# A change to a kernel

A Trainium2 kernel in raw Bass. Each change is traced through the code before it is run; then its result is given, and at the end why.

## The inputs

From the reference program:

~~~python
kernel_name = 'mk_metaformer_d2_conv_nchw512_r4_37a0b8'
~~~

The reference program's inputs, by name, type and shape:

~~~text
x: float32 [16, 128, 32, 32]
L0_conv_conv_w: float32 [128, 8, 3, 3]
L0_conv_bn1_gamma: float32 [128]
L0_conv_bn1_beta: float32 [128]
L0_conv_bn2_gamma: float32 [128]
L0_conv_bn2_beta: float32 [128]
L0_conv_prelu_a: float32 [128]
L0_ffn_W_router: float32 [128, 8]
L0_ffn_W1: float32 [8, 128, 512]
L0_ffn_b1: float32 [8, 512]
L0_ffn_W2: float32 [8, 512, 128]
L0_ffn_b2: float32 [8, 128]
L1_conv_w_v: float32 [16, 16, 8]
L1_conv_w1: float32 [8, 16, 8]
L1_conv_gn_gamma: float32 [64]
L1_conv_gn_beta: float32 [64]
L1_conv_w2: float32 [9, 8]
L1_conv_b2: float32 [9]
L1_ffn_gate_w: float32 [16, 128]
L1_ffn_gate_b: float32 [16]
L1_ffn_w1: float32 [16, 128, 64]
L1_ffn_w3: float32 [16, 128, 64]
L1_ffn_w2: float32 [16, 64, 128]
~~~

## The kernel

This version passes the check below. Parts that the changes do not touch are left out, as marked.

~~~python
from collections import namedtuple
from contextlib import ExitStack, contextmanager
import numpy as np
import concourse.bass as bass
from concourse import mybir
from concourse.alu_op_type import AluOpType as ALU
ACT = mybir.ActivationFunctionType
AX = mybir.AxisListType
F32, F16, BF16 = mybir.dt.float32, mybir.dt.float16, mybir.dt.bfloat16
I32, U32 = mybir.dt.int32, mybir.dt.uint32
IMAGES, C, SIDE = 16, 128, 32
PIX = SIDE * SIDE
TOKENS = IMAGES * PIX
HALF = 512
P = 128
TILES = TOKENS // P
FLIGHT = 4
# ... lines 18 to 21 left out
E0, H0 = 8, 512
# ... lines 23 to 28 left out
FIELD = 256
RING, OUTS, LANDINGS = 8, 8, 4
# ... lines 31 to 38 left out
BLOCK = 512
BT, BLOCKS = BLOCK // P, TOKENS // BLOCK
# ... lines 41 to 48 left out
WCOLS = 4 * H0 + C
EPS_C, EPS = 1e-6, 1e-5
REGION = TOKENS + SLOT
UNITS, UNIT_TILES = TOKENS // HALF, HALF // P
SPAN_UNITS = (2, 2, 2, 3, 3, 4, 4, 4, 4, 4)
SPANS, SPAN = len(SPAN_UNITS), max(SPAN_UNITS) * UNIT_TILES
SPAN_FIRST = [sum(SPAN_UNITS[:c]) for c in range(SPANS)]
SPAN_OF = [c for c in range(SPANS) for _ in range(SPAN_UNITS[c])]
ROW_UNITS, SENT_SETS = 12, 5
EARLY = 6
FIRST_TILES = sum(SPAN_UNITS[:EARLY + 1]) * UNIT_TILES + PAIRS
TABLES_AT, BIAS_AT, ROWS_AT = 25, 24, 27
BASE_AT = {8 + 2 * e: e for e in range(E0)}
# ... lines 62 to 64 left out
PAIR_LIST = [(a, b) for a in range(E0) for b in range(a + 1, E0)]
# ... lines 66 to 74 left out
def wait_apart(engine, sem, value, passed):
    engine.wait_ge(sem, value)
# ... lines 77 to 79 left out
def setup_constants(nc, env, a):
    with ExitStack() as ctx:
# ... lines 82 to 92 left out
        def _(dve):
# ... lines 94 to 97 left out
            dve.memset(env.eps[:, 0:1], EPS_C).then_inc(cast, 1)
            dve.memset(env.eps[:, 1:2], EPS).then_inc(cast, 1)
            dve.memset(env.eps[:, 2:3], 0.0).then_inc(cast, 1)
            dve.memset(env.ones32[:, :], 1.0).then_inc(cast, 1)
            dve.wait_ge(cast, 7)
def chain(engine, sem):
    count = [0]
    def link(instruction):
        count[0] += 1
        instruction.then_inc(sem, 1)
        engine.wait_ge(sem, count[0])
    return link
def phase_norm0(nc, env, a):
    X, Y = env.X, env.Y
    with ExitStack() as ctx:
        sem = lambda n: ctx.enter_context(nc.semaphore(n))
        loaded = [sem(f"n0_loaded{q}") for q in range(2)]
        cent_ready, sq_ready, var_ready = sem("n0_cent_ready"), sem("n0_sq_ready"), sem("n0_var_ready")
        ln_ready, rstd_ready, norm_free = sem("n0_ln_ready"), sem("n0_rstd_ready"), sem("n0_norm_free")
        zeroed, stats = sem("n0_zeroed"), sem("n0_stats")
        sq = [ctx.enter_context(nc.sbuf_tensor(f"n0_sq{k}", [P, HALF], F32)) for k in range(FLIGHT)]
        rs = [ctx.enter_context(nc.sbuf_tensor(f"n0_rs{k}", [P, HALF], F32)) for k in range(FLIGHT)]
        bank = lambda i: env.psum[i // 2][:, i % 2 * HALF:(i % 2 + 1) * HALF]
        cent, var = [bank(k) for k in range(FLIGHT)], [bank(FLIGHT + k) for k in range(FLIGHT)]
# ... lines 122 to 144 left out
        def _(pe):
# ... lines 146 to 149 left out
            def unit(i, k, last):
                pe.wait_ge(sq_ready, i * FLIGHT + k + 1)
                pe.matmul(var[k], env.avg[:, :], sq[k][:, :], start=True, stop=True).then_inc(var_ready, 1)
# ... lines 153 to 160 left out
        def _(act):
            def square(n, k):
                act.wait_ge(cent_ready, n + 1)
                act.activation(sq[k][:, :], cent[k], ACT.Square).then_inc(sq_ready, 1)
            def unit(i, k, last):
# ... lines 166 to 169 left out
                act.activation(rs[k][:, :], var[k], ACT.Ln, bias=env.eps[:, 0:1], scale=1.0).then_inc(ln_ready, 1)
                act.wait_ge(ln_ready, n + 1)
                act.activation(rs[k][:, :], rs[k][:, :], ACT.Exp, scale=-0.5).then_inc(rstd_ready, 1)
# ... lines 173 to 177 left out
        def _(dve):
            dve.sem_inc(norm_free, FLIGHT)
            def unit(i, k, last):
                n = i * FLIGHT + k
                dve.wait_ge(rstd_ready, n + 1)
# ... lines 183 to 187 left out
def phase_conv(nc, env, a):
    Y, CONV, par = env.Y, env.CONV, env.par
    with ExitStack() as ctx:
        sem = lambda n: ctx.enter_context(nc.semaphore(n))
        sb = lambda n, s, d=F32: ctx.enter_context(nc.sbuf_tensor(n, s, d))
        w_loaded, w_sign, w_spread, w_turned, w_ready = (sem(f"cv_w_{x}") for x in ("loaded", "sign", "spread", "turned", "ready"))
        var1, rs1, coef1, border = sem("cv_var1"), sem("cv_rs1"), sem("cv_coef1"), sem("cv_border")
        sign_ready, conv_ready, evac_free, stats, steps, asteps = (sem(f"cv_{x}") for x in
            ("sign_ready", "conv_ready", "evac_free", "stats", "steps", "asteps"))
        var2, rs2 = sem("cv_var2"), sem("cv_rs2")
# ... lines 198 to 214 left out
        def _(dve):
# ... lines 216 to 218 left out
            for k in range(TAPS):
                dve.tensor_tensor(
                    spread[:, k, :].rearrange("p (g i) -> p g i", i=GROUP_IN),
                    sg[:, :].rearrange("p (i k) -> p k i", k=TAPS)[:, k:k + 1, :].broadcast_to([P, C // GROUP_IN, GROUP_IN]),
                    env.mask_group[:, :].unsqueeze(2).broadcast_to([P, C // GROUP_IN, GROUP_IN]),
# ... lines 224 to 227 left out
            dve.tensor_tensor(B1, b1, tmp, ALU.subtract).then_inc(coef1, 1)
# ... lines 229 to 237 left out
            link(dve.tensor_scalar(dev[:, :], cw[:, :], wmean, None, ALU.subtract))
# ... lines 239 to 257 left out
            link(dve.tensor_tensor(B2, b2, tmp, ALU.subtract))
        @block.scalar
        def _(act):
# ... lines 261 to 266 left out
            link(act.activation(lnv1, vari1, ACT.Ln, bias=env.eps[:, 1:2], scale=1.0))
            act.activation(rstd1, lnv1, ACT.Exp, scale=-0.5).then_inc(rs1, 1)
            act.wait_ge(coef1, 1)
            act.wait_ge(border, 2)
            def sign(n, q):
                act.wait_ge(evac_free, n + 1)
                act.activation(padded[q][:, 1:1 + SIDE, 1:1 + SIDE],
                               image(Y, n).rearrange("p (h w) -> p h w", w=SIDE), ACT.Sign, bias=B1, scale=A1)\
                   .then_inc(sign_ready, 1)
            def evacuate(n, q):
                act.wait_ge(conv_ready, n + 1)
                act.activation(image(CONV, n), env.psum[2 + q][:, :], ACT.Copy).then_inc(evac_free, 1)
# ... lines 279 to 287 left out
            link(act.activation(wln, wss, ACT.Ln, scale=1.0 / (GROUP_IN * TAPS - 1)))
            act.activation(wrs, wln, ACT.Exp, scale=-0.5).then_inc(rs1, 1)
            act.wait_ge(var2, 1)
            link(act.activation(lnv2, sv, ACT.Ln, bias=env.eps[:, 1:2], scale=1.0))
            act.activation(rstd2, lnv2, ACT.Exp, scale=-0.5).then_inc(rs2, 1)
# ... lines 293 to 317 left out
def experts0(nc, env, ctx, tables, weights_ready, early_rows, all_rows, pad, turn_later, take_later):
    W, Y = env.weights, env.Y
    sem = lambda n: ctx.enter_context(nc.semaphore(n))
    taken = [0]
    def view(cols, dtype=F32):
        size = cols if dtype in (F32, U32) else cols // 2
        first, taken[0] = taken[0], taken[0] + size
        part = Y[:, first:first + size]
        return part if dtype is F32 else part.bitcast(dtype)
    landed = [sem(f"m0_landed{k}") for k in range(RING // 2)]
    rows_ready, turned, x_ready, xl_ready = sem("m0_rows_ready"), sem("m0_turned"), sem("m0_x_ready"), sem("m0_xl_ready")
    h_ready, hi_ready, h_split, y_ready = ([sem(f"m0_{n}{e}") for e in range(2)] for n in ("h_ready", "hi_ready", "h_split", "y_ready"))
    part_ready, out_ready, result_free = (sem(f"m0_{n}") for n in ("part_ready", "out_ready", "result_free"))
    stored, ready = [sem(f"m0_stored{k}") for k in range(LANDINGS)], sem("m0_ready")
# ... lines 332 to 342 left out
    at = lambda i: bass.ds(i % RING, 1)
    gate = lambda i, g: rows[:, at(i), C + g:C + g + 1].rearrange("p k c -> p (k c)")
    count = lambda engine, k, low, high: engine.value_load(env.totals[0:1, k:k + 1], min_val=low, max_val=high)
    def experts_sync(sp):
        def group(j, pads, base=0):
            def announce(k):
                sp.wait_ge(landed[k % (RING // 2)], j * 32 + (16 if k < RING // 2 else 32))
                sp.sem_inc(rows_ready, 1)
# ... lines 351 to 375 left out
        pool.indirect_dma_start(env.yt, bass.IndirectOffsetOnAxis(ap=token[:, k:k + 1], axis=0), result[:, k, :], None,
                                bounds_check=TOKENS - 1, oob_is_err=False).then_inc(stored[k % LANDINGS], 16)
# ... lines 378 to 392 left out
    def experts_tensor(pe):
        def turn_rows(i):
            pe.wait_ge(rows_ready, i + 1)
            pe.wait_ge(x_ready, i + 1)
            pe.wait_ge(xl_ready, i + 1)
            for part_ in range(2):
                mm = pe.matmul(turn[part_],
                               halves[:, at(i), part_ * C:(part_ + 1) * C].rearrange("p k c -> p (k c)"), idh[:, :], start=True, stop=True)
            mm.then_inc(turned, 1)
        def up(i, e, expert):
            w = W[:, expert * WCOLS:(expert + 1) * WCOLS]
            pe.wait_ge(x_ready, i + 2)
            for m in range(KM):
# ... lines 406 to 408 left out
                high, low = w[:, m * P:(m + 1) * P], w[:, H0 + m * P:H0 + (m + 1) * P]
                pe.matmul(out, high, xh, start=True, stop=False)
                pe.matmul(out, low, xh, start=False, stop=False)
# ... lines 412 to 416 left out
        def down(i, e, expert):
# ... lines 418 to 423 left out
            for k in range(KM):
                cols = slice(k * P, (k + 1) * P)
                high, low = w[:, 2 * H0 + k * P:2 * H0 + (k + 1) * P], w[:, 3 * H0 + k * P:3 * H0 + (k + 1) * P]
                pe.matmul(y[e], hh[e][:, cols], high, start=(k == 0), stop=False)
                pe.matmul(y[e], hh[e][:, cols], low, start=False, stop=False)
# ... lines 429 to 447 left out
        for entry in range(ENTRIES):
# ... lines 449 to 451 left out
            if entry % 2 == 0:
                word = pe.value_load(env.words[0:1, entry // 2:entry // 2 + 1], min_val=0, max_val=FIELD ** 3 - 1)
                first, final = word % FIELD, word // FIELD % FIELD
            else:
                first, final = word // FIELD % FIELD + 1, word // FIELD ** 2
            with maybe_loop(pe, first, final) as i:
                tile(i, pair, pair)
            tile(final, pair, following)
    def experts_scalar(act):
        def take(i):
            act.wait_ge(turned, i + 1)
            if not isinstance(i, int) or i > 0:
                act.wait_ge(h_ready[1], i * 2)
            act.activation(xh[0:C - 1, :], turn[0][0:C - 1, :], ACT.Copy).then_inc(x_ready, 1)
# ... lines 466 to 478 left out
        def tile(i):
# ... lines 480 to 482 left out
            act.activation(part[:, :], y[0], ACT.Copy, scale=gate(i, 0)).then_inc(part_ready, 1)
# ... lines 484 to 501 left out
    def experts_vector(dve):
        def take(i):
            dve.wait_ge(turned, i + 1)
# ... lines 505 to 507 left out
        def low(i, e, h):
            cols = part_cols[h]
            dve.wait_ge(hi_ready[e], i * 2 + h + 1)
            dve.scalar_tensor_tensor(hl[e][:, cols], hidden[e][h], 0.0, hh[e][:, cols], ALU.max, ALU.subtract).then_inc(h_split[e], 1)
        take(0)
        take_later(dve)
        for e in range(2):
            for h in range(2):
                low(0, e, h)
        take(1)
        def tile(i):
            low(i + 1, 0, 0)
            take(i + 2)
            low(i + 1, 0, 1)
            low(i + 1, 1, 0)
            low(i + 1, 1, 1)
# ... lines 524 to 536 left out
        with dve.Fori(early, total) as i:
            tile(i)
        for k in range(OUTS - 1):
            i = total + k
            dve.wait_ge(result_free, i + 1)
            dve.tensor_scalar(token[:, bass.ds(i % OUTS, 1)], env.lane, 0.0, float(TOKENS), ALU.mult, ALU.add).then_inc(out_ready, 1)
    return Programs(experts_sync, send, experts_gpsimd, experts_tensor, experts_scalar, prepare, experts_vector, result_free)
def phase_tokens0(nc, env, a):
    X, Y, CONV, par, W = env.X, env.Y, env.CONV, env.par, env.weights
    with ExitStack() as ctx:
        sem = lambda n: ctx.enter_context(nc.semaphore(n))
# ... lines 548 to 555 stand in the diff
        sent, padded = [sem(f"d0_sent{k}") for k in range(SENT_SETS)], [sem(f"d0_padded{k}") for k in range(2)]
        tables = sem("r0_tables")
        w_loaded, based, high, low = sem("w0_loaded"), sem("w0_based"), sem("w0_high"), sem("w0_low")
        wr, both = sb("t0_wr", [P, E0]), sb("t0_both", [P, C + E0])
        mix_u, mix_r = sb("t0_mix_u", [P, P]), sb("t0_mix_r", [P, P])
        edge = sb("t0_edge", [P, 2])
# ... lines 562 to 568 stand in the diff
        v = {k: sb(f"r0_{k}", [P, SPAN])[:, :] for k in
             ("top1", "top2", "rev1", "rev2", "gap", "ex", "g1", "g2", "swap", "hi", "lo", "pid", "rank")}
        spent = [k[:, :, :].rearrange("p t e -> p (t e)") for k in (l, hit, l2)]
        named = Y[:, E0 * H0 - 2 * P:E0 * H0]
        at = [0]
        def cut(n):
            at[0] += n
            return named[:, at[0] - n:at[0]]
        tiles1, cum1, first1, work = (cut(PAIRS) for _ in range(4))
        from0, later, base2, from2 = cut(PAIRS + 1), cut(LATER + 1), cut(LATER), cut(LATER + 1)
        lane2, eights, table, inside = cut(1), cut(1), cut(2), cut(1)
        cum2, first2, delta2 = spent[0][:, 0:LATER + 1], spent[1][:, 0:LATER], spent[2][:, 0:LATER]
        whole1, whole2, whole8 = work.bitcast(I32), spent[0][:, LATER + 1:LATER + 1 + PAIRS].bitcast(I32), eights.bitcast(I32)
        words2, ends = spent[1][0:1, LATER:LATER + PAIRS // 2], Y[0:1, E0 * H0 - 3 * P:E0 * H0 - 3 * P + PAIRS].bitcast(I32)
        last_row = Y[:, 0:E0 * H0]
        raw = Y[:, E0 * H0:E0 * 3 * H0].rearrange("p (e n) -> p e n", e=E0)
        rest0 = E0 * 3 * H0
        b2, rest = (Y[0:E0, rest0 + k * C:rest0 + (k + 1) * C] for k in range(2))
        parts = [Y[0:E0, rest0 + (4 + k) * C // 2:rest0 + (5 + k) * C // 2].bitcast(BF16) for k in range(3)]
        biasrow = W[:, :].rearrange("p (e n) -> p e n", n=WCOLS)[:, :, 4 * H0:4 * H0 + C].bitcast(BF16)
        halves = rows[:, :, :].rearrange("p t c -> p (t c)").bitcast(F16).rearrange("p (t c) -> p t c", t=ROW_UNITS * UNIT_TILES)
        mixture = [env.psum[0][:, k * HALF:(k + 1) * HALF] for k in range(2)]
        turned = env.psum[1:3]
        prefix, spare = env.psum[3][:, 0:(SPAN + 1) * PAIRS], env.psum[3][:, HALF:PIX]
        A2, B2, alpha = par[:, 7:8], par[:, 8:9], par[:, 4:5]
        rest_alpha, bias = edge[:, 0:1], edge[:, 1:2]
        half = lambda buf, n: buf[:, n * HALF:(n + 1) * HALF]
        place = lambda j: j // 2 * HALF + j % 2 * (C + E0)
        tiles_of = lambda n: turned[n % 2][:, :].rearrange("p (b q) -> p b q", b=2)[:, :, 0:2 * (C + E0)]\
            .rearrange("p b (s c) -> p b s c", s=2)
        by_bank = lambda ap: ap.rearrange("p (b s) c -> p b s c", b=2)
        block = ctx.enter_context(nc.Block())
        def rows_of(n):
            first = n % ROW_UNITS * UNIT_TILES
            return halves[:, first:first + UNIT_TILES, :]
        def tiles_in(c):
            return SPAN_UNITS[c] * UNIT_TILES
        def span_rows(c):
            first = SPAN_FIRST[c] % ROW_UNITS * UNIT_TILES
            return rows[:, first:first + tiles_in(c), :]
        def slots_of(c):
            return slice(SPAN_FIRST[c] * UNIT_TILES, SPAN_FIRST[c] * UNIT_TILES + tiles_in(c))
        def sent_by(c):
            return sum(tiles_in(k) for k in range(c % SENT_SETS, c + 1, SENT_SETS)) * 16
        def rows_free(engine, c):
            for n in range(SPAN_FIRST[c], SPAN_FIRST[c] + SPAN_UNITS[c]):
                if n >= ROW_UNITS and (n == SPAN_FIRST[c] or SPAN_OF[n - ROW_UNITS] != SPAN_OF[n - 1 - ROW_UNITS]):
                    earlier = SPAN_OF[n - ROW_UNITS]
                    engine.wait_ge(sent[earlier % SENT_SETS], sent_by(earlier))
        def step_at(n, long_step, short_step):
            done = [c for c in range(SPANS) if SPAN_FIRST[c] + SPAN_UNITS[c] - 1 + (long_step if SPAN_UNITS[c] == 4 else short_step) == n]
# ... lines 620 to 633 left out
        def weights_ready(pe):
            pe.wait_ge(low, 2 * E0)
            pe.wait_ge(w_loaded, 16 * (E0 + 5))
        def turn_later(pe):
            pe.wait_ge(counted, 3)
            pe.transpose(turned[1][0:1, HALF:HALF + P], table[:, 1:2], env.idf[:, :]).then_inc(counted, 1)
        def take_later(dve):
            dve.wait_ge(counted, 4)
            dve.tensor_scalar(env.row_table[:, P:2 * P], turned[1][0:1, HALF:HALF + P], float(SLOT), None, ALU.mult).then_inc(tables, 1)
        experts = experts0(nc, env, ctx, tables, weights_ready, early_rows, all_rows, pad, turn_later, take_later)
        @block.sync
        def _(sp):
            sp.dma_start(wr[:, :], a["w_router"]).then_inc(wr_loaded, 16)
            sp.dma_start(env.xg[0:SLOT, :], env.zero[:, :]).then_inc(padded[0], 16)
            sp.wait_ge(sum_ready, E0 * H0 // HALF)
            sp.dma_start(last_row, a["w1_last"]).then_inc(w_loaded, 16)
            for e in range(E0):
                sp.wait_ge(sum_ready, E0 * H0 // HALF + (e + 1) * 2 * H0 // HALF)
# ... lines 652 to 654 left out
            sp.wait_ge(w_loaded, 16 * (E0 + 1))
            sp.dma_start(b2, a["b2"].rearrange("o (e c) -> (o e) c", e=E0)).then_inc(w_loaded, 16)
            sp.wait_ge(based, E0 + 1)
            for k in range(3):
                sp.wait_ge(w_loaded, 16 * (E0 + 2 + k))
# ... lines 660 to 662 left out
        def _(pe):
            pe.wait_ge(wr_loaded, 16)
            pe.matmul(spare[:, 0:E0], env.cen[:, :], wr[:, :], start=True, stop=True).then_inc(wr_turned, 1)
# ... lines 666 to 674 left out
            def turn(n):
                pe.wait_ge(x_ready, n + 1)
                if n >= 2:
                    pe.wait_ge(taken, n - 1)
                for j in range(UNIT_TILES):
                    at = n * HALF + j * P
                    mm = pe.matmul(turned[n % 2][:, place(j):place(j) + C + E0], X[:, at:at + P], both[:, :], start=True, stop=True)
                mm.then_inc(rows_ready, 1)
            def ranks(c, part):
                m = tiles_in(c)
                if part == 0:
                    pe.wait_ge(summed, c + 1)
                    pe.matmul(prefix[:, 0:(m + 1) * PAIRS], env.idf[:, :], seen[:, :].unsqueeze(1).broadcast_to([P, m + 1, PAIRS]),
# ... lines 688 to 690 left out
                for t in range(0, 6) if part == 0 else range(6, m):
                    mm = pe.matmul(prefix[:, (t + 1) * PAIRS:(m + 1) * PAIRS], env.ones16[:, :],
                                   hot[:, t:t + 1, :].broadcast_to([P, m - t, PAIRS]), start=False, stop=(t == m - 1))
# ... lines 694 to 712 left out
        def _(act):
            act.preload_act_table_set("natural_log_exp_and_others")
            act.wait_ge(coef, 1)
            def positive(n):
                act.wait_ge(sum_ready, n + 1)
                if n >= 2:
                    act.wait_ge(mixed, n - 1)
                act.activation(r[n % 2][:, :], u[n % 2][:, :], ACT.Relu, bias=B2, scale=1.0).then_inc(relu_ready, 1)
            def keep(n):
                act.wait_ge(mixed, n + 1)
                act.activation(half(X, n), mixture[n % 2], ACT.Identity, bias=bias, scale=1.0).then_inc(x_ready, 1)
            def square(n):
                act.wait_ge(rows_ready, n + 1)
# ... lines 726 to 745 stand in the diff
                act.activation(v["ex"][:, 0:m], v["gap"][:, 0:m], ACT.Exp).then_inc(exp_ready, 1)
            def round_weights(e):
                act.wait_ge(based, e + 1)
                act.wait_ge(sum_ready, min(UNITS, -(-(e + 1) * WCOLS // HALF)))
                at = e * WCOLS
                act.activation(W[:, at:at + H0], raw[:, e, 0:H0], ACT.Copy, scale=WSCALE).then_inc(high, 1)
                act.activation(W[:, at + 2 * H0:at + 3 * H0], raw[:, e, H0:2 * H0], ACT.Copy, scale=WSCALE).then_inc(high, 1)
            positive(0)
            positive(1)
            keep(0)
            for n in range(UNITS):
# ... lines 757 to 769 left out
        @block.vector
        def _(dve):
            link = chain(dve, steps)
            dve.memset(seen[:, :], 0.0).then_inc(summed, 1)
            dve.tensor_scalar(mix_u[:, :], env.idf[:, :], alpha, None, ALU.mult).then_inc(mats_ready, 1)
            link(dve.tensor_scalar(rest_alpha, alpha, -1.0, 1.0, ALU.mult, ALU.add))
            dve.tensor_scalar(mix_r[:, :], env.idf[:, :], rest_alpha, None, ALU.mult).then_inc(mats_ready, 1)
            dve.tensor_tensor(bias, alpha, B2, ALU.mult).then_inc(coef, 1)
            def residual(n):
                if n >= 2:
                    dve.wait_ge(mixed, n - 1)
# ... lines 781 to 791 stand in the diff
            taken_for = lambda c: (SPAN_FIRST[c] + SPAN_UNITS[c])
            def views(c):
                m = tiles_in(c)
                return {k: x[:, 0:m] for k, x in v.items()}, l[:, 0:m, :], hit[:, 0:m, :], l2[:, 0:m, :], hot[:, 0:m, :], m
            def choose(c):
                w, ls, hs, l2s, _, m = views(c)
                dve.wait_ge(taken, taken_for(c))
                link(dve.tensor_reduce(w["top1"], ls, AX.X, ALU.max))
                link(dve.tensor_tensor(hs, ls, over_e(w["top1"]), ALU.is_equal))
                link(dve.tensor_tensor(hs, hs, rev(m), ALU.mult))
                link(dve.tensor_reduce(w["rev1"], hs, AX.X, ALU.max))
# ... lines 803 to 805 left out
                dve.tensor_tensor(w["gap"], w["top2"], w["top1"], ALU.subtract).then_inc(gap_ready, 1)
            def pair(c):
# ... lines 808 to 813 left out
                dve.tensor_tensor(w["hi"], w["lo"], w["hi"], ALU.subtract)
                link(dve.tensor_scalar(w["pid"], w["lo"], -1.0, float(E0), ALU.mult, ALU.add))
                link(dve.scalar_tensor_tensor(w["pid"], w["lo"], float(E0 - 1), w["pid"], ALU.add, ALU.mult))
# ... lines 817 to 819 left out
                dve.tensor_tensor(hots, w["pid"].unsqueeze(2).broadcast_to([P, m, PAIRS]),
                                  env.pair_no.unsqueeze(1).broadcast_to([P, m, PAIRS]), ALU.is_equal).then_inc(hot_ready, 1)
            def share(c):
# ... lines 823 to 830 left out
                link(dve.tensor_tensor(w["lo"], w["g1"], w["g2"], ALU.subtract))
                link(dve.tensor_tensor(w["swap"], w["swap"], w["lo"], ALU.mult))
                dve.tensor_tensor(tail(0), w["g2"], w["swap"], ALU.add)
                link(dve.tensor_tensor(tail(1), w["g1"], w["swap"], ALU.subtract))
# ... lines 835 to 845 left out
            def base(e):
                dve.wait_ge(w_loaded, 16 * (e + 2))
                dve.tensor_tensor(raw[:, e, 0:H0], raw[:, e, 0:H0], last_row[:, e * H0:(e + 1) * H0], ALU.subtract).then_inc(based, 1)
            def low_weights(e):
                at = e * WCOLS
                dve.wait_ge(high, 2 * e + 2)
                for k in range(2):
                    dve.scalar_tensor_tensor(W[:, at + (2 * k + 1) * H0:at + (2 * k + 2) * H0], raw[:, e, k * H0:(k + 1) * H0], WSCALE,
                                             W[:, at + 2 * k * H0:at + (2 * k + 1) * H0], ALU.mult, ALU.subtract).then_inc(low, 1)
            def bias_parts():
                dve.wait_ge(w_loaded, 16 * (E0 + 2))
                link(dve.tensor_scalar(b2, b2, WSCALE ** 2, None, ALU.mult))
                link(dve.tensor_copy(parts[0], b2))
                link(dve.tensor_tensor(rest, b2, parts[0], ALU.subtract))
                link(dve.tensor_copy(parts[1], rest))
                link(dve.tensor_tensor(rest, rest, parts[1], ALU.subtract))
                link(dve.tensor_copy(parts[2], rest))
            def counts_to_words(words, cums, tiles, out):
                two = lambda x: x[0:1, :].rearrange("p (a b) -> p a b", b=2)
                link(dve.scalar_tensor_tensor(words, two(cums)[:, :, 0], float(FIELD + 1), two(tiles)[:, :, 0], ALU.mult, ALU.subtract))
                link(dve.scalar_tensor_tensor(words, two(cums)[:, :, 1], float(FIELD ** 2), words, ALU.mult, ALU.add))
                link(dve.tensor_scalar(out, words, -float(FIELD ** 2 + FIELD), None, ALU.add))
            def first_tables():
# ... lines 869 to 874 left out
                link(dve.tensor_tensor_scan(cum1, tiles1, env.eps[:, 2:3].broadcast_to([P, PAIRS]), 0.0, ALU.add, ALU.add))
                dve.tensor_copy(env.totals[:, 1:2], cum1[0:1, PAIRS - 1:PAIRS])
                counts_to_words(work[0:1, 0:PAIRS // 2], cum1, tiles1, env.words[:, 0:PAIRS // 2])
                dve.tensor_tensor(first1, cum1, tiles1, ALU.subtract)
                link(dve.scalar_tensor_tensor(from0[:, 1:], seen_early[:, :], float(SLOT), env.pair_no, ALU.is_ge, ALU.mult))
                link(dve.tensor_scalar(base2[:, 0:8], from0[:, 1 + PAIRS - 8:], float(REGION // SLOT), None, ALU.mult))
                link(dve.scalar_tensor_tensor(from0[:, 1:], from0[:, 1:], float(REGION // SLOT), first1, ALU.mult, ALU.subtract))
                link(dve.tensor_tensor(work, from0[:, 1:], from0[:, 0:PAIRS], ALU.subtract))
# ... lines 883 to 894 left out
            def later_tables():
# ... lines 896 to 900 left out
                link(dve.tensor_tensor(later[:, 9:], later[:, 9:], full[:, :], ALU.subtract))
                link(dve.tensor_scalar(later[:, 9:], later[:, 9:], 1.0, None, ALU.max))
                link(dve.tensor_tensor_scan(cum2, later, env.eps[:, 2:3].broadcast_to([P, LATER + 1]), 0.0, ALU.add, ALU.add))
# ... lines 904 to 907 left out
                link(dve.tensor_tensor(first2, cum2[:, 1:], later[:, 1:], ALU.subtract))
                link(dve.tensor_tensor(from2[:, 1:], base2, first2, ALU.subtract))
                link(dve.tensor_tensor(delta2, from2[:, 1:], from2[:, 0:LATER], ALU.subtract))
# ... lines 911 to 916 left out
            dve.tensor_copy(both[:, C:C + E0], spare[:, 0:E0]).then_inc(mats_ready, 1)
# ... lines 918 to 945 left out
            choose(SPANS - 1)
            pair(SPANS - 1)
            share(SPANS - 1)
            route(SPANS - 1)
            later_tables()
            experts.vector(dve)
        @block.gpsimd
        def _(pool):
            pool.sem_inc(experts.result_free, OUTS)
            def scatter(c, t):
                at = SPAN_FIRST[c] * UNIT_TILES + t
                pool.indirect_dma_start(env.xg, bass.IndirectOffsetOnAxis(ap=env.slot[:, at:at + 1], axis=0),
                                        span_rows(c)[:, t, :], None).then_inc(sent[c % SENT_SETS], 16)
            def known(c):
                pool.wait_ge(normed, SPAN_FIRST[c] + SPAN_UNITS[c])
                wait_apart(pool, routed, c + 1, env.passed)
            def keep_pace(c, t):
                unit = SPAN_FIRST[c] + SPAN_UNITS[c] - 1 + (4 if SPAN_UNITS[c] == 4 else 2) + t // 4
                if unit < UNITS and t % 4 == 0:
                    pool.wait_ge(sq_ready, unit * UNIT_TILES + 1)
                if unit + 1 < UNITS and t % 4 == 2:
                    pool.wait_ge(x_ready, unit + 2)
            for c in range(SPANS - 2):
                known(c)
                for t in range(tiles_in(c)):
                    keep_pace(c, t)
                    scatter(c, t)
            known(SPANS - 2)
            rest = [(c, t) for c in (SPANS - 2, SPANS - 1) for t in range(tiles_in(c))]
# ... lines 975 to 982 left out
def phase_involution(nc, env, a, out):
    X, par = env.X, env.par
    with ExitStack() as ctx:
        names = ("gathered0 gathered1 turned x_added cent_ready sq_ready var_ready ln_ready rstd_ready y_ready t_ready v_ready "
                 "padded_ready e2_ready group_ready group_taken gvar_ready gln_ready grstd_ready gain_ready coef_ready "
                 "tf_ready relu_ready split_ready tap_ready product_ready summed pool_summed pool_joined own_joined w_loaded w_ready border sent").split()
        S = {n: ctx.enter_context(nc.semaphore(f"iv_{n}")) for n in names}
        sb = lambda n, s, d=F32: ctx.enter_context(nc.sbuf_tensor(f"iv_{n}", s, d))
# ... lines 991 to 994 left out
        sq, rs, y = (sb(n, [P, PIX]) for n in ("sq", "rs", "y"))
# ... lines 996 to 1022 left out
        def _(sp):
# ... lines 1024 to 1026 left out
            def reload(n, q):
                sp.wait_ge(S["turned"], n * 2 + 2)
# ... lines 1029 to 1049 left out
        def _(pool):
# ... lines 1051 to 1058 left out
            pool.tensor_tensor(wb[0:64, :, :], w2[0:64, :, :], wa[0:64, :, :], ALU.subtract).then_inc(S["w_ready"], 1)
# ... lines 1060 to 1085 left out
        def _(pe):
            def turn(n, q, h):
# ... lines 1088 to 1095 left out
                mm.then_inc(S["turned"], 1)
# ... lines 1097 to 1101 left out
            def variance(n, h):
                pe.wait_ge(S["sq_ready"], n * 2 + h + 1)
                pe.wait_ge(S["split_ready"], n + 1)
                pe.matmul(D[0][:, halves[h]], env.avg[:, :], sq[:, halves[h]], start=True, stop=True).then_inc(S["var_ready"], 1)
# ... lines 1106 to 1132 left out
            def body(n, q, ahead):
                first = isinstance(n, int) and n == 0
                tap(n, q, 0)
                if first:
# ... lines 1137 to 1144 left out
                if not first:
# ... lines 1146 to 1149 left out
                if not first:
# ... lines 1151 to 1179 left out
        def _(act):
            act.preload_act_table_set("natural_log_exp_and_others")
            def square(n, h):
                act.wait_ge(S["cent_ready"], n * 2 + h + 1)
                act.activation(sq[:, halves[h]], cent[h], ACT.Square).then_inc(S["sq_ready"], 1)
            def rstd(n, h):
# ... lines 1186 to 1188 left out
                act.activation(part, D[0][:, halves[h]], ACT.Ln, bias=env.eps[:, 0:1], scale=1.0).then_inc(S["ln_ready"], 1)
                act.wait_ge(S["ln_ready"], j)
                act.activation(part, part, ACT.Exp, scale=-0.5).then_inc(S["rstd_ready"], 1)
            def values(n, q):
                if not isinstance(n, int) or n > 0:
                    act.wait_ge(S["product_ready"], n * TAPS - TAPS + 2)
                for h in range(2):
                    act.wait_ge(S["v_ready"], n * 2 + h + 1)
                    act.activation(xv[q][:, 1 + 16 * h:17 + 16 * h, 1:1 + SIDE], D[1][:, halves[h]].rearrange("p (h w) -> p h w", w=SIDE),
                                   ACT.Copy).then_inc(S["padded_ready"], 1)
            def moments(n):
                act.wait_ge(S["t_ready"], n + 1)
                act.activation(unread[0][:, :], D[0][:, :], ACT.Copy, scale=1.0 / PIX, accum_out=t[:, 0:1]).then_inc(S["e2_ready"], 1)
                act.activation(unread[1][:, :], D[0][:, :], ACT.Square, scale=PIX ** -0.5, accum_out=t[:, 1:2]).then_inc(S["e2_ready"], 1)
            def coefficients(n):
                act.wait_ge(S["group_ready"], n + 1)
                act.activation(t[:, 4:6], D[1][:, 0:2], ACT.Copy, scale=-1.0).then_inc(S["group_taken"], 1)
                act.wait_ge(S["group_taken"], n + 1)
                act.activation(t[:, 7:8], t[:, 4:5], ACT.Identity, bias=t[:, 5:6], scale=t[:, 4:5]).then_inc(S["gvar_ready"], 1)
                act.wait_ge(S["gvar_ready"], n + 1)
                act.activation(t[:, 8:9], t[:, 7:8], ACT.Ln, bias=env.eps[:, 1:2], scale=-1.0).then_inc(S["gln_ready"], 1)
                act.wait_ge(S["gln_ready"], n + 1)
                act.activation(t[:, 9:10], t[:, 8:9], ACT.Exp, scale=-0.5).then_inc(S["grstd_ready"], 1)
                act.wait_ge(S["grstd_ready"], n + 1)
                act.activation(t[:, 10:11], t[:, 9:10], ACT.Copy, scale=gn[:, 0:1]).then_inc(S["gain_ready"], 1)
                act.wait_ge(S["gain_ready"], n + 1)
                act.activation(t[:, 11:12], t[:, 4:5], ACT.Identity, bias=gn[:, 1:2], scale=t[:, 10:11]).then_inc(S["coef_ready"], 1)
            def relu(n, q):
                act.wait_ge(S["coef_ready"], n + 1)
                act.activation(D[0][:, :], D[0][:, :], ACT.Relu, bias=t[:, 11:12], scale=t[:, 10:11]).then_inc(S["tf_ready"], 1)
                act.wait_ge(S["tf_ready"], n + 1)
                act.activation(ct[q][:, :], D[0][:, :], ACT.Copy).then_inc(S["relu_ready"], 1)
            def norm(n):
                for h in range(2):
                    square(n, h)
                for h in range(2):
                    rstd(n, h)
# ... lines 1226 to 1243 left out
        def _(dve):
# ... lines 1245 to 1247 left out
            def add_x(n, h):
                dve.wait_ge(S["turned"], n * 2 + h + 1)
                dve.tensor_tensor(half(X, n, h), D[1][:, 0:HALF], half(X, n, h), ALU.add).then_inc(S["x_added"], 1)
            def norm(n, h):
                dve.wait_ge(S["rstd_ready"], n * 2 + h + 1)
# ... lines 1253 to 1255 left out
            def split(n, q):
                dve.wait_ge(S["relu_ready"], n + 1)
                dve.tensor_tensor(ct[q][64:128, :], D[0][64:128, :], ct[q][64:128, :], ALU.subtract).then_inc(S["split_ready"], 1)
# ... lines 1259 to 1277 left out
            def body(n, q, ahead):
                first = isinstance(n, int) and n == 0
                for k in range(TAPS):
                    product(n, q, k)
                    if first and k < 2:
# ... lines 1283 to 1303 left out
def phase_gate1(nc, env, a):
    X, XN, WT = env.X, env.XN, env.WT
    with ExitStack() as ctx:
        names = ("gate_loaded w_loaded w_ready cleared cent_ready sq_ready var_ready ln_ready rs_ready xn_ready kept logits_ready ex_ready "
                 "sel_ready rank_ready ranked wp_ready w_turned wt_ready steps ends_ready decided").split()
        S = {n: ctx.enter_context(nc.semaphore(f"g1_{n}")) for n in names}
        sb = lambda n, s, d=F32: ctx.enter_context(nc.sbuf_tensor(f"g1_{n}", s, d))
        gate_w, gate_b, before_mask = sb("gate_w", [P, E1]), sb("gate_b", [P, E1]), sb("before_mask", [P, G1, G1])
        sq, rs, xs = ([sb(f"{n}{q}", [P, BLOCK]) for q in range(2)] for n in ("sq", "rs", "xs"))
# ... lines 1313 to 1316 left out
        place, keep = sb("place", [P, BT, G1]), sb("keep", [P, BT, G1])
        sel = sb("sel", [P, BT, G1], BF16)
        total, taken, room, need = sb("total", [P, BT]), sb("taken", [P, G1]), sb("room", [P, G1]), sb("need", [P, G1])
# ... lines 1320 to 1322 left out
        cent, var, logits = ([env.psum[i][:, q * HALF:(q + 1) * HALF] for q in range(2)] for i in range(3))
        rank = env.psum[3][:, 0:BT * G1].rearrange("p (s g) -> p s g", g=G1)
        tot, turned = env.psum[3][:, BT * G1:BT * G1 + G1], env.psum[3][:, HALF:PIX]
        loads = [(gate_w[:, :], a["gate_w"]), (gate_b[:, :], a["gate_b"].broadcast_to([P, E1])),
                 (before_mask[:, :, :], a["k_before"].broadcast_to([P, G1, G1]))]
# ... lines 1328 to 1332 left out
        def blocks(engine, body, last=None):
# ... lines 1334 to 1354 left out
        def _(pe):
# ... lines 1356 to 1358 left out
            def variance(n, q):
                pe.wait_ge(S["sq_ready"], n + 1)
                pe.matmul(var[q], env.avg[:, :], sq[q][:, :], start=True, stop=True).then_inc(S["var_ready"], 1)
# ... lines 1362 to 1368 left out
            def ranks(n):
                pe.wait_ge(S["sel_ready"], n + 1)
                pe.wait_ge(S["ranked"], n + 2)
                pe.matmul(rank, env.idf[:, :], taken[:, :].unsqueeze(1).broadcast_to([P, BT, G1]), start=True, stop=False)
# ... lines 1373 to 1379 left out
            def turn_weights(n):
                pe.wait_ge(S["wp_ready"], n + 1)
                pe.wait_ge(S["wt_ready"], n + 1)
                for s in range(BT):
                    mm = pe.matmul(turned[:, s * P:(s + 1) * P], parts[:, s, :], env.idb[:, :], start=True, stop=True)
# ... lines 1385 to 1398 left out
        def _(act):
# ... lines 1400 to 1403 left out
            def norm(n, q):
                act.wait_ge(S["cent_ready"], n + 1)
                act.activation(sq[q][:, :], cent[q], ACT.Square).then_inc(S["sq_ready"], 1)
                act.wait_ge(S["var_ready"], n + 1)
                act.activation(rs[q][:, :], var[q], ACT.Ln, bias=env.eps[:, 1:2], scale=1.0).then_inc(S["ln_ready"], 1)
                act.wait_ge(S["ln_ready"], n + 1)
                act.activation(rs[q][:, :], rs[q][:, :], ACT.Exp, scale=-0.5).then_inc(S["rs_ready"], 1)
                act.wait_ge(S["xn_ready"], n + 3)
                act.activation(cols(XN, n % BLOCKS), xs[q][:, :], ACT.Copy).then_inc(S["kept"], 1)
                act.wait_ge(S["logits_ready"], n + 1)
                act.wait_ge(S["ranked"], n + 1)
                act.activation(scores[q][:, :, :, :].rearrange("p s g e -> p (s g e)"), logits[q][:, 0:BT * E1], ACT.Exp, scale=-1.0)\
                    .then_inc(S["ex_ready"], 1)
            def take_weights(n):
                act.wait_ge(S["w_turned"], n + 2)
                act.activation(cols(WT, n), turned, ACT.Copy).then_inc(S["wt_ready"], 1)
# ... lines 1420 to 1425 left out
        def _(dve):
            dve.sem_inc(S["ranked"], 2)
            dve.sem_inc(S["xn_ready"], 2)
            wide = lambda ap: ap.unsqueeze(3).broadcast_to([P, BT, G1, 2])
# ... lines 1430 to 1436 left out
            def select(n, q):
# ... lines 1438 to 1441 left out
                step(n, 2, dve.tensor_tensor(biased[:, :, :, :].rearrange("p s g e -> p s (g e)"),
                                             scores[q][:, :, :, :].rearrange("p s g e -> p s (g e)"),
                                             gate_b[:, :].unsqueeze(1).broadcast_to([P, BT, E1]), ALU.add))
                step(n, 3, dve.tensor_tensor(group[:, :, :], biased[:, :, :, 0], biased[:, :, :, 1], ALU.add))
                own = group[:, :, :].unsqueeze(3).broadcast_to([P, BT, G1, G1])
                other = group[:, :, :].unsqueeze(2).broadcast_to([P, BT, G1, G1])
# ... lines 1448 to 1450 left out
                step(n, 6, dve.tensor_tensor(flat(tie), flat(tie), mask16[:, :, :].rearrange("p g h -> p (g h)")
                                             .unsqueeze(1).broadcast_to([P, BT, G1 * G1]), ALU.mult))
                step(n, 7, dve.tensor_tensor(flat(above), flat(above), flat(tie), ALU.add))
                step(n, 8, dve.tensor_reduce(place[:, :, :], above[:, :, :, :], AX.X, ALU.add))
                dve.tensor_scalar(sel[:, :, :], place[:, :, :], float(TOP_G), None, ALU.is_lt).then_inc(S["sel_ready"], 1)
# ... lines 1456 to 1459 left out
            def weigh(n, q):
                dve.wait_ge(S["rank_ready"], n + 1)
                step(n, 12, dve.scalar_tensor_tensor(keep[:, :, :], rank, float(CAP), total[:, :].unsqueeze(2).broadcast_to([P, BT, G1]),
# ... lines 1463 to 1485 left out
            dve.memset(taken[:, :], 0.0).then_inc(S["decided"], 1)
# ... lines 1487 to 1502 left out
def phase_experts1(nc, env, a, out):
    X, XN, WT, served = env.X, env.XN, env.WT, env.served
    with ExitStack() as ctx:
        names = "up_ready sig_steps mid_ready down_ready x_done sent".split()
        S = {n: ctx.enter_context(nc.semaphore(f"e1_{n}")) for n in names}
        sb = lambda n, s, d=F32: ctx.enter_context(nc.sbuf_tensor(f"e1_{n}", s, d))
# ... lines 1509 to 1551 left out
        def _(act):
            act.preload_act_table_set("natural_log_exp_and_others")
            last = act.value_load(served[0:1, G1:G1 + 1], min_val=G1, max_val=G1 * BLOCKS)
            with act.Fori(0, last) as i:
                for q in range(2):
                    j, s = i * 6 + q * 3, sig[q]
                    act.wait_ge(S["up_ready"], j + 1)
                    act.activation(s[:, :], A[q], ACT.Exp, scale=-1.0).then_inc(S["sig_steps"], 1)
                    act.wait_ge(S["sig_steps"], j + 1)
                    act.activation(s[:, :], s[:, :], ACT.Ln, bias=env.ones32[:, 0:1], scale=1.0).then_inc(S["sig_steps"], 1)
                    act.wait_ge(S["sig_steps"], j + 2)
                    act.activation(s[:, :], s[:, :], ACT.Exp, scale=-1.0).then_inc(S["sig_steps"], 1)
# ... lines 1564 to 1597 left out
def build(nc, a, out):
    env = Env()
    with ExitStack() as ctx:
        sb = lambda n, s, d=F32: ctx.enter_context(nc.sbuf_tensor(n, s, d))
        env.X = sb("X", [P, TOKENS])
        env.cen, env.avg, env.idf = sb("cen", [P, P]), sb("avg", [P, P]), sb("idf", [P, P])
        env.ltri, env.ones16, env.idb = sb("ltri", [P, P], BF16), sb("ones16", [P, P], BF16), sb("idb", [P, P], BF16)
        env.ones32 = sb("ones32", [P, 1])
        env.small = sb("small", [P, SMALL])
        env.mask_group = env.small[:, 0:16]
        env.rev = env.small[:, 16:24]
        env.pair_no = env.small[:, 24:24 + PAIRS]
        env.lane = env.small[:, 52:53]
        env.par, env.eps = sb("par", [P, 9]), sb("eps", [P, 3])
        env.slot, env.totals = sb("slot", [P, TILES], U32), sb("totals", [1, 2], I32)
        env.row_table = sb("row_table", [1, 2 * P], I32)
        env.token_no = env.small[:, SMALL - TILES:SMALL]
        env.words = sb("words", [1, ENTRIES // 2], I32)
        env.zero = sb("zero_row", [P, ROW])
        env.passed = ctx.enter_context(nc.semaphore("passed"))
        env.bnst = sb("bnst", [P, IMAGES * 12])
        env.psum = [ctx.enter_context(nc.psum_tensor(f"ps{i}", [P, 2 * HALF], F32)) for i in range(4)]
        xg = nc.dram_tensor("dispatched", ((PAIRS + 1) * REGION, ROW), F32, kind="Internal").ap()
        yt = nc.dram_tensor("expert_out", (TOKENS, C), F32, kind="Internal").ap()
        env.xg, env.yt = xg, yt
# ... lines 1623 to 1708 left out
~~~

## The check

Each version is built for the chip and then run in the instruction-level simulator with its race detector on. The run must end, and the outputs must be finite and agree with the reference within bounds. A version can fail by a data race, a semaphore race, a deadlock, NaN or inf, wrong values, a read of memory that it has not written, or a refusal by the build. The simulator fills memory that was never written with NaN and refuses most reads of bytes that still belong to an earlier tile. The race detector takes semaphore waits and drains, with what follows from them, as order. Queue order serves between TensorE's matmuls and transposes, except in the row-tile case below; on another engine it does not order a compute instruction's write after an earlier compute instruction's read, whatever the distance. It also counts as data races, when nothing orders them, two engines on one PSUM bank and 32-partition quadrant, reads included; two matmuls from different row tiles of one tiling mode into one bank and quadrant; and two Pool instructions in which different Q7 cores both read or both write the same 16 partitions, the cores being counted from each operand's start partition. A wait on an engine's compute instruction covers its earlier compute instructions. Most reads of SBUF or PSUM bytes last written under another tensor's name are refused, padding included.

## Change 1, to the kernel above

~~~diff
--- before.py
+++ after.py
@@ -548,8 +548,8 @@
         sb = lambda n, s, d=F32: ctx.enter_context(nc.sbuf_tensor(n, s, d))
         wr_loaded, wr_turned, mats_ready, coef = sem("t0_wr_loaded"), sem("t0_wr_turned"), sem("t0_mats_ready"), sem("t0_coef")
         sum_ready, relu_ready, mixed, x_ready = sem("t0_sum_ready"), sem("t0_relu_ready"), sem("t0_mixed"), sem("t0_x_ready")
-        rows_ready, sq_ready, ln_ready, rstd_ready, scaled = (sem(f"t0_{x}") for x in
-            ("rows_ready", "sq_ready", "ln_ready", "rstd_ready", "scaled"))
+        rows_ready, sq_ready, ln_ready, rstd_ready = (sem(f"t0_{x}") for x in
+            ("rows_ready", "sq_ready", "ln_ready", "rstd_ready"))
         normed, taken, steps = sem("t0_normed"), sem("t0_taken"), sem("t0_steps")
         hot_ready, prefix_ready, gap_ready, exp_ready = (sem(f"r0_{x}") for x in ("hot_ready", "prefix_ready", "gap_ready", "exp_ready"))
         routed, summed, counted, ends_ready = sem("r0_routed"), sem("r0_summed"), sem("r0_counted"), sem("r0_ends_ready")
@@ -562,7 +562,7 @@
         u = [sb(f"t0_u{k}", [P, HALF]) for k in range(2)]
         r = [sb(f"t0_r{k}", [P, HALF]) for k in range(2)]
         rows = sb("d0_rows", [P, ROW_UNITS * UNIT_TILES, ROW])
-        sq, var, rstd = sb("t0_sq", [P, UNIT_TILES, C]), sb("t0_var", [P, UNIT_TILES]), sb("t0_rstd", [P, UNIT_TILES])
+        sq, var, rstd = sb("t0_sq", [P, UNIT_TILES, C]), sb("t0_var", [P, UNIT_TILES]), sb("t0_rstd", [P, 2, UNIT_TILES])
         l, hit, l2 = (sb(f"r0_{x}", [P, SPAN, E0]) for x in ("l", "hit", "l2"))
         hot = sb("r0_hot", [P, SPAN, PAIRS], BF16)
         seen, seen_early, full = sb("r0_seen", [P, PAIRS]), sb("r0_seen_early", [P, PAIRS]), sb("r0_full", [P, PAIRS])
@@ -726,20 +726,21 @@
                 for j in range(UNIT_TILES):
                     act.activation(sq[:, j, :], turned[n % 2][:, place(j):place(j) + C], ACT.Square, accum_out=var[:, j:j + 1]).then_inc(sq_ready, 1)
             def normalize(n):
+                scale = rstd[:, n % 2, :]
                 act.wait_ge(sq_ready, (n + 1) * UNIT_TILES)
-                act.activation(rstd[:, :], var[:, :], ACT.Ln, bias=env.eps[:, 1:2], scale=1.0 / C).then_inc(ln_ready, 1)
+                if n >= 2:
+                    act.wait_ge(taken, n - 1)
+                act.activation(scale, var[:, :], ACT.Ln, bias=env.eps[:, 1:2], scale=1.0 / C).then_inc(ln_ready, 1)
                 act.wait_ge(ln_ready, n + 1)
-                act.activation(rstd[:, :], rstd[:, :], ACT.Exp, scale=-0.5).then_inc(rstd_ready, 1)
-                act.wait_ge(rstd_ready, n + 1)
-                for j in range(UNIT_TILES):
-                    at = turned[n % 2][:, place(j):place(j) + C + E0]
-                    act.activation(at, at, ACT.Copy, scale=rstd[:, j:j + 1]).then_inc(scaled, 1)
+                act.activation(scale, scale, ACT.Exp, scale=-0.5).then_inc(rstd_ready, 1)
                 c = SPAN_OF[n]
                 if n == SPAN_FIRST[c]:
                     rows_free(act, c)
                     act.activation(span_rows(c)[:, :, C + 2], env.token_no[:, slots_of(c)], ACT.Copy)
-                act.wait_ge(scaled, (n + 1) * UNIT_TILES)
-                act.activation(by_bank(rows_of(n)[:, :, 0:C]), tiles_of(n)[:, :, :, 0:C], ACT.Copy).then_inc(normed, 1)
+                act.wait_ge(rstd_ready, n + 1)
+                for j in range(UNIT_TILES):
+                    act.activation(rows_of(n)[:, j, 0:C], turned[n % 2][:, place(j):place(j) + C], ACT.Copy, scale=scale[:, j:j + 1])\
+                       .then_inc(normed, 1)
             def shares(c):
                 act.wait_ge(gap_ready, c + 1)
                 m = tiles_in(c)
@@ -781,11 +782,16 @@
                 dve.scalar_tensor_tensor(u[n % 2][:, :], half(CONV, n), A2, half(Y, n), ALU.mult, ALU.add).then_inc(sum_ready, 1)
             def scores(n):
                 first = (n - SPAN_FIRST[SPAN_OF[n]]) * UNIT_TILES
-                dve.wait_ge(normed, n + 1)
-                dve.tensor_copy(by_bank(l[:, first:first + UNIT_TILES, :]), tiles_of(n)[:, :, :, C:C + E0])
+                scale = rstd[:, n % 2, :]
+                dve.wait_ge(rstd_ready, n + 1)
+                dve.tensor_tensor(by_bank(l[:, first:first + UNIT_TILES, :]), tiles_of(n)[:, :, :, C:C + E0],
+                                  by_bank(scale.unsqueeze(2).broadcast_to([P, UNIT_TILES, E0])), ALU.mult)
                 at = rows_of(n)
-                dve.tensor_tensor(by_bank(at[:, :, C:2 * C]), tiles_of(n)[:, :, :, 0:C], by_bank(at[:, :, 0:C]), ALU.subtract)\
-                   .then_inc(taken, 1)
+                for j in range(UNIT_TILES):
+                    dve.wait_ge(normed, n * UNIT_TILES + j + 1)
+                    low = dve.scalar_tensor_tensor(at[:, j, C:2 * C], turned[n % 2][:, place(j):place(j) + C], scale[:, j:j + 1], at[:, j, 0:C],
+                                                   ALU.mult, ALU.subtract)
+                low.then_inc(taken, 1)
             over_e = lambda x: x.unsqueeze(2).broadcast_to([P, x.shape[1], E0])
             rev = lambda m: env.rev.unsqueeze(1).broadcast_to([P, m, E0])
             flat = lambda x: x.rearrange("p t e -> p (t e)")
~~~

### Trace

1. The diff, hunk by hunk.
 - Semaphores: `scaled` goes; the other t0 names stay.
 - Buffers: `t0_rstd` grows from [P, 4] to [P, 2, 4] fp32, which is 16 bytes more per partition.
 - ScalarE `normalize(n)`: touches `rstd[:, n % 2, :]`, `var`, `turned[n % 2]`, `rows`, `taken`, `ln_ready`, `rstd_ready` and `normed`. The in-place scaling of PSUM is dropped. Four Copy instructions with a scale pointer replace one, and `normed` rises by 4 a unit.
 - VectorE `scores(n)`: waits on `rstd_ready`, multiplies the logits by the scale from PSUM into `l`, then runs four `scalar_tensor_tensor` instructions gated on `normed` values n*4+j+1. The last one increments `taken`.

2. The `scaled` removal. Its printed waits were `act.wait_ge(scaled, (n + 1) * UNIT_TILES)` and the increments in the loop, and both are gone. The final Copy now reads raw PSUM with `scale=scale[:, j:j + 1]`, so no in-place write precedes it. Its needs are the matmul result (`square(n)` waits on `rows_ready`, n+1) and the scale (`act.wait_ge(rstd_ready, n + 1)` stands before the loop). Unit 0 waits for 1 and unit 31 for 32, with one Exp increment per unit. The counts agree.

3. Is `rstd` overwritten while VectorE still reads it? Slot n % 2 was last read by `scores(n-2)`. ScalarE waits `taken >= n - 1`. At n=2 that is 1, the increment from `scores(0)`; at n=16 it is 15, from `scores(14)`; at n=31 it is 30, from `scores(29)`. The increment sits on the j=3 instruction, and a wait on an engine's instruction covers the earlier ones, including the logits multiply. ScalarE's own old reads were completed before `scores(n-2)` could pass its last `normed` wait. The double buffer is safe.

4. Can the new `taken` wait deadlock? `turn(n)` on TensorE already waits `taken >= n - 1`, and `square(n)`, which provides the `sq_ready` count that normalize needs, waits for `rows_ready` n+1. By the time `sq_ready` reaches (n+1)*4 the `taken` value is already there. The added wait creates no new cycle.

5. `var` is single. Ln of unit n reads it, then `act.wait_ge(ln_ready, n + 1)` follows on the same queue before any later square in program order. This order is kept from before, and `var` is ready through `sq_ready`.

6. Other consumers of `normed`. `known(c)` on Pool still has `pool.wait_ge(normed, SPAN_FIRST[c] + SPAN_UNITS[c])`, which counts units. For c=0 it asks for 2, now reached after two pieces of unit 0. Does Pool then scatter unfinished rows? The next line waits `routed` c+1. The printed order on VectorE is choose, pair, share, route; `choose(c)` waits `taken >= taken_for(c)` (2 for c=0), and `scores` has waited for `normed` up to 8 before that. So `routed` implies all high halves, low halves and the token column, because the token Copy precedes the `normed` pieces on ScalarE. This weakened wait is covered for the printed spans. The wait for the last span, if any, is in lines 975 to 982, which are left out.

7. Legality and shapes. The logits multiply has one PSUM input ([P, 2, 2, 8]) and one SBUF input broadcast over E0, with SBUF output; the Trainium skill's PSUM page allows at most one tensor input from PSUM. The low part has in0 in PSUM, a [P,1] SBUF scalar and in1 in SBUF as fp16. `low` is local to `scores`, so `low_weights` still sees the outer semaphore. Values are x*scale for high and x*scale - high for low, as before.

8. PSUM banks. `place(j)` gives 0, 136, 512, 648: j=0 and 1 are in the first bank of `turned[n % 2]`, j=2 and 3 in the second, over all 128 partitions. Before, VectorE began with `dve.wait_ge(normed, n + 1)`, after ScalarE's last access to the pair. Now it begins with `dve.wait_ge(rstd_ready, n + 1)`. The increment for that is on the Exp, and ScalarE's next PSUM accesses are the four Copy reads of the same banks. What separates the VectorE read of `tiles_of(n)[:, :, :, C:C + E0]` from ScalarE's read of `turned[n % 2][:, place(0):place(0) + C]`? ScalarE waits only for its own `rstd_ready`, and for a span's first unit also `sent`. Neither depends on `scores(n)`. In the other direction, VectorE has only the Exp. In unit 0, `rstd_ready` reaches 1, VectorE reads columns 128 to 135 and 264 to 271 in the first bank and the same in the second, while ScalarE reads columns 0 to 127. The columns are disjoint, but the bank and quadrants are the same. The PSUM page states that such a pair collides, reads against reads included, and the check counts it.

9. The per-piece loop repeats it. For j=0 VectorE waits `normed >= 4n+1`, met when ScalarE finishes piece 0. VectorE then reads the first bank for j=0 while ScalarE reads piece 1 at column 136 of that bank. The same holds for j=2 against piece 3 in the second bank. At n=31, `normed` 125 lets VectorE read the first bank while piece 1 gives 126. The gating is per piece, whereas the hazard is per bank.

10. Could an unseen line order the two? The VectorE loop in 918 to 945 and the ScalarE loop in 757 to 769 are left out, and some unit could have VectorE held by a wait on later ScalarE work. For every unit to be safe, VectorE would have to know all four Copies of unit n before it starts `scores(n)`, and nothing printed gives that.

11. Weighing. Data flow, buffer reuse, counts and values close. Step 8 finds two engines' unordered reads of one bank and quadrant, first in unit 0 and again in each unit, with step 9 as a second instance. Since no wait stands between them, the race detector should report it on the first units, before any value comparison. The forecast is a data race from a PSUM bank conflict between ScalarE's `normalize` Copies and VectorE's `scores`.

Verdict before the run: it fails with a data race (chance of passing: 5 in 100).

### Result

The version failed with a data race.

~~~text
PsumBankConflict: PSUM bank conflict (core 0): Activation READ(ps1) and the earlier DVE READ(ps1) both use PSUM bank 2, partitions 0-31, and nothing orders them: the earlier instruction is DVE instruction #145 and engine Activation is only synchronized with DVE instructions through #143.
Prior Instruction I-15655 : DVE TensorTensor wait:S[t0_rstd_ready]>=1 out=[dt.float32@r0_l_set:[[128, 128], [1, 32]]] in=[dt.float32@ps1_set+128:[[1024, 128], [512, 2], [136, 2], [1, 8]], dt.float32@t0_rstd_set:[[8, 128], [1, 4], [0, 8]]] op=AluOpType.mult 
Current Instruction I-14804 : ACT Activation wait:S[t0_rstd_ready]>=1 out=[dt.float16@d0_rows_set:[[12576, 128], [1, 128]]] in=[dt.float32@ps1_set:[[1024, 128], [1, 128]], 0, dt.float32@t0_rstd_set:[[8, 128], [1, 1]], 0] func=ActivationFunctionType.Copy  update:S[t0_normed]++1
~~~

## Trying a fix

Steps 8 and 9 found it. DVE TensorTensor #145 and ACT's first Copy both read `ps1`, PSUM bank 2, after `t0_rstd_ready`>=1; Activation knows DVE only through #143. `scores(n)` must wait for all four Copies, and `normed` can count units again, as `known` expects.

~~~diff
--- before.py
+++ after.py
@@ -740,6 +740,6 @@
                 act.wait_ge(rstd_ready, n + 1)
                 for j in range(UNIT_TILES):
-                    act.activation(rows_of(n)[:, j, 0:C], turned[n % 2][:, place(j):place(j) + C], ACT.Copy, scale=scale[:, j:j + 1])\
-                       .then_inc(normed, 1)
+                    piece = act.activation(rows_of(n)[:, j, 0:C], turned[n % 2][:, place(j):place(j) + C], ACT.Copy, scale=scale[:, j:j + 1])
+                piece.then_inc(normed, 1)
             def shares(c):
                 act.wait_ge(gap_ready, c + 1)
@@ -784,10 +784,9 @@
                 first = (n - SPAN_FIRST[SPAN_OF[n]]) * UNIT_TILES
                 scale = rstd[:, n % 2, :]
-                dve.wait_ge(rstd_ready, n + 1)
+                dve.wait_ge(normed, n + 1)
                 dve.tensor_tensor(by_bank(l[:, first:first + UNIT_TILES, :]), tiles_of(n)[:, :, :, C:C + E0],
                                   by_bank(scale.unsqueeze(2).broadcast_to([P, UNIT_TILES, E0])), ALU.mult)
                 at = rows_of(n)
                 for j in range(UNIT_TILES):
-                    dve.wait_ge(normed, n * UNIT_TILES + j + 1)
                     low = dve.scalar_tensor_tensor(at[:, j, C:2 * C], turned[n % 2][:, place(j):place(j) + C], scale[:, j:j + 1], at[:, j, 0:C],
                                                    ALU.mult, ALU.subtract)
~~~

The last Copy alone raises `normed`, so `normed >= n + 1` puts every ScalarE read of both banks before VectorE's first. It also covers the Exp that wrote the scale. ScalarE returns to that pair only in `square(n + 2)`, after `taken` and `rows_ready`. Counts run 1 to 32 on both sides, and Pool's wait is in units again. A fault in the left-out loops, hidden by the early stop, is the remaining risk. Chance of passing: 88 in 100.

The patched version passed the check.

The run confirms that one `normed` increment on the fourth Copy, waited for at the start of `scores(n)`, orders the pair; the patched version was not run on a chip. The patch cures the fault. It gives up the change's early start after the Exp and its per-piece gating, so VectorE cannot read the first bank while ScalarE reads the second. "Must wait for all four Copies" was too strong for the whole of `scores(n)`: the logits multiply reads both banks and needs an order against all four, but a low part needs one only against the two Copies of its own bank. The sentence on `square(n + 2)` holds for units 0 to 29; units 30 and 31 have no such call, and what uses their banks next is partly in left-out lines. In-place scaling stays dropped. The unit count also keeps Pool's wait in `known(c)` exact, though no run tested that alone.

## Why change 1 failed

The rule is the PSUM page's and the check's: two engines may not use one PSUM bank and 32-partition quadrant at once, reads against reads included. Before the change, `dve.wait_ge(normed, n + 1)` protected these lines, with one increment on ScalarE's last PSUM read of the unit.

A chip would be harmed where the streams overlap: the PSUM page measured ScalarE-read with VectorE-read raising `PSUM_COLLISION` and returning wrong data.

The trace in hindsight. The forecast was right, and step 8 decided it. Step 9 names a second conflict inside the per-piece loop; its values 125 and 126 for unit 31 recount correctly. It was not run to a message of its own, and the patched version lacks it, since VectorE waits for all four Copies first. Step 6 found Pool's wait weakened but covered by `routed`; the patched version restores its unit count without touching that line. Step 5's "before any later square in program order" rests on the left-out ScalarE loop, and step 6's reading of `routed` rests on the left-out body of `route`; the failure does not test either. Step 10 left open whether unseen lines order the pair; the message settles that for unit 0. Its "VectorE would have to know all four Copies" is too strong: a wait of ScalarE on VectorE's read would also order a pair, and nothing printed gives that either. Step 8's "for a span's first unit also `sent`" is too wide: `rows_free` waits only where `n >= ROW_UNITS`, so spans 0 to 4, units 0 to 11, have no such wait. Neither slip changes the forecast.

To carry over. When a wait on a consumer of a PSUM tile is moved earlier, or split per piece, list every access the other engine still makes to that bank and quadrant after the new release point, reads included. Ordering the data values is not enough.
